# A change to a kernel

A Trainium2 kernel in raw Bass. Each change is traced through the code before it is run; then its result is given, and at the end why.

## The inputs

From the reference program:

~~~python
kernel_name = 'mk_cond_seq_d2_seqx_r8_5b48ae'
~~~

The reference program's inputs, by name, type and shape:

~~~text
x: float32 [32, 128, 128]
cond_1024: float32 [32, 128]
mask_BxSxSx11_ik0: int32 [32, 128, 128, 11]
L0_cond_W_mod: float32 [128, 768]
L0_cond_b_mod: float32 [768]
L0_cond_W_qkv: float32 [128, 3072]
L0_cond_W_out: float32 [1024, 128]
L0_cond_b_out: float32 [128]
L0_cond_W1: float32 [128, 512]
L0_cond_b1: float32 [512]
L0_cond_W2: float32 [512, 128]
L0_cond_b2: float32 [128]
L1_cond_W_self: float32 [128, 256]
L1_cond_b_self: float32 [128]
L1_cond_w_bias: float32 [11]
L1_cond_b_bias: float32 []
L1_cond_Wq: float32 [2, 128, 128]
L1_cond_bq: float32 [2, 128]
L1_cond_Wk: float32 [2, 128, 128]
L1_cond_bk: float32 [2, 128]
L1_cond_Wout: float32 [2, 16, 8, 128]
L1_cond_bout: float32 [2, 128]
~~~

## The kernel

This version passes the check below. Parts that the changes do not touch are left out, as marked.

~~~python
import numpy as np
import concourse.bass as bass
from concourse import mybir
from contextlib import ExitStack
B, T, D = 32, 128, 128
PAIRS = B // 2
HEADS, DH = 16, 64
INNER = HEADS * DH
CHUNKS = INNER // 128
MLP = 512
MCH = MLP // 128
EPS = 1e-5
# ... lines 13 to 20 left out
BM = 2 * NG
# ... lines 22 to 30 left out
class Programs:
    def __init__(self, sync=None, gpsimd=None, tensor=None, scalar=None, vector=None, **parts):
        self.sync, self.gpsimd, self.tensor, self.scalar, self.vector = sync, gpsimd, tensor, scalar, vector
        self.parts = parts
# ... lines 35 to 37 left out
def zero_wait(eng, s, value):
    if not isinstance(value, int) or value > 0:
        eng.wait_ge(s, value)
KEPT = 11
def setup_phase(nc, g, a, ctx):
    def sb(name, shape, dt=F32):
        return ctx.enter_context(nc.sbuf_tensor(name, shape, dt))
    def sem(name):
        return ctx.enter_context(nc.semaphore(name))
    cT = sb("cT_sb", [128, B])
# ... lines 48 to 57 left out
    col_ps = g.bank[0][:, 0:5 * B].rearrange("p (j b) -> p j b", j=5)
    row_ps = g.bank[1][0:B, 0:256].rearrange("p (j f) -> p j f", j=2)
    SPLIT = 512
    PARTS = 3 * INNER // SPLIT
    ORDER = (0, 2, 1, 3, 4, 5)
    cond_loaded = sem("cond_loaded")
    wmod_loaded = sem("wmod_loaded")
    wself_loaded = sem("wself_loaded")
    wqkv_loaded = [sem(f"wqkv_loaded{n}") for n in range(PARTS)]
    w1_loaded = sem("w1_loaded")
    small_loaded = sem("small_loaded")
    b_modT_loaded = sem("b_modT_loaded")
    rows_stored = sem("rows_stored")
    sig_exp = sem("sig_exp")
    silu_steps = sem("silu_steps")
    cols_ready = sem("cols_ready")
    rows_ready = sem("rows_ready")
    cols_saved = sem("cols_saved")
# ... lines 76 to 90 stand in the diff
        kept = [(g.w_out[:], a["w_out"].rearrange("(c p) f -> p c f", c=CHUNKS)),
                (g.b1T[:], a["b1T"]), (g.w2[:], a["w2"].rearrange("(c p) f -> p c f", c=MCH)),
                (g.gqk_w[:], a["gqkT"]), (g.gqk_b[:], a["gbT"]), (g.gout_w[:], a["w_goutT"]),
                (g.b_self[:], a["b_self"].partition_broadcast(128)),
                (g.b_gout[:], a["b_gout"].partition_broadcast(128)),
                (g.w_bias[:], a["w_bias"].partition_broadcast(128)),
                (g.b_bias[:], a["b_bias"].partition_broadcast(128)),
                (g.blockmask[:], a["blockmask"])]
        assert len(kept) == KEPT
        for dst, src in kept:
            sp.dma_start(dst, src).then_inc(g.kept_loaded, 16)
    def gpsimd(pool):
        pool.memset(g.ident[:], 0.0).then_inc(ident_steps, 1)
        pool.wait_ge(ident_steps, 1)
        pool.affine_select(out=g.ident[:], in_=g.ident[:], compare_op=ALU.not_equal, fill=1.0, base=0,
                           pattern=[[-1, 128]], channel_multiplier=1).then_inc(ident_steps, 1)
# ... lines 107 to 109 left out
        for dst, src in small:
            pool.dma_start(dst, src).then_inc(small_loaded, 16)
# ... lines 112 to 116 left out
    def scalar(act):
        act.wait_ge(cond_loaded, 16)
        act.activation(sigT[:], cT[:], ACT.Exp, scale=-1.0).then_inc(sig_exp, 1)
        for n in ORDER:
            act.wait_ge(wqkv_loaded[n], 16)
            cols = slice(n * SPLIT, (n + 1) * SPLIT)
            act.activation(g.wq_hi[:, cols], w_raw[:, cols], ACT.Copy,
                           scale=QSCALE if n < 2 else 1.0).then_inc(hi_ready, 1)
        act.wait_ge(w1_loaded, 16)
        act.activation(g.w1_hi[:], w1_raw[:], ACT.Copy).then_inc(hi_ready, 1)
    def make_silu(dve):
        dve.wait_ge(sig_exp, 1)
        dve.tensor_scalar(sigT[:], sigT[:], 1.0, None, ALU.add).then_inc(silu_steps, 1)
        dve.wait_ge(silu_steps, 1)
# ... lines 131 to 146 stand in the diff
        dve.tensor_copy(rows[:, 2, :], row_ps[:, 1, :]).then_inc(g.row_steps, 1)
        dve.wait_ge(g.row_steps, 2)
        dve.tensor_tensor(rows[:, 1, :], rows[:, 0, :], b_out[:], ALU.mult).then_inc(g.row_steps, 1)
    def split(dve, k):
        n = ORDER[k]
        cols = slice(n * SPLIT, (n + 1) * SPLIT)
        dve.wait_ge(hi_ready, k + 1)
        dve.scalar_tensor_tensor(out=g.wq_lo[:, cols], in0=w_raw[:, cols],
                                 scalar=QSCALE if n < 2 else 1.0,
                                 in1=g.wq_hi[:, cols].bitcast(F32),
                                 op0=ALU.mult, op1=ALU.subtract).then_inc(g.split_ready, 1)
    def split_w1(dve):
# ... lines 159 to 176 stand in the diff
    TS = T // PAIRS
    CELLS = BM + ROWCH * TS
    raw = g.early[:, 0:CELLS * L].bitcast(I32).rearrange("p (r l) -> p r l", l=L)
    val = g.early[:, CELLS * L:2 * CELLS * L].rearrange("p (r l) -> p r l", l=L)
    off = g.early[:, 0:PAIRS * BM]
    cells_loaded = sem("e_cells_loaded")
    cells_cast = sem("e_cells_cast")
    cells_summed = sem("e_cells_summed")
    cells_weighted = sem("e_cells_weighted")
    labels_summed = sem("e_labels_summed")
# ... lines 187 to 192 left out
    def sums_of(i, which):
        at = bass.ds(i * TS, TS) if not isinstance(i, int) else slice(i * TS, i * TS + TS)
        return g.sums[:, which].rearrange("p (j t) -> p j t", j=CELLS // TS)[:, :, at]
    def load(sp, i):
        toks = bass.ds(i * TS, TS) if not isinstance(i, int) else slice(i * TS, i * TS + TS)
        sp.dma_start(raw[:, 0:BM, :].rearrange("p r l -> p (r l)"),
                     adj_p[i][:, :, 0:NG, :].rearrange("b t m l -> t b (m l)")).then_inc(cells_loaded, 16)
        for c in range(ROWCH):
            dst = raw[:, BM + c * TS:BM + c * TS + TS, :].rearrange("p t l -> p (t l)")
            rows = g.adj[8 * c:8 * c + 8, 0:MAIN, toks, :] if c < 4 else g.adj[:, MAIN:NG, toks, :]
            sp.dma_start(dst, rows.rearrange("b m t l -> b m (t l)")).then_inc(cells_loaded, 16)
    def cast(act, i):
        act.wait_ge(cells_loaded, i * (16 * LOADS) + 16 * LOADS)
        zero_wait(act, labels_summed, i)
# ... lines 207 to 219 left out
    def turn_sums(pe):
        pe.wait_ge(labels_summed, PAIRS)
        for which in range(2):
            for c in range(ROWCH):
                last = pe.transpose(g.bank[which][:, c * T:c * T + T],
                                    g.sums[:, which, PAIRS * BM + c * T:PAIRS * BM + c * T + T], g.ident[:])
        last.then_inc(sums_turned, 1)
    def make_bias(dve):
        first = slice(0, PAIRS * BM)
# ... lines 229 to 233 left out
        dve.tensor_copy(g.sums[:, 0, first].rearrange("p (i j k) -> p i j k", i=PAIRS, k=TS),
                        off.rearrange("p (j i k) -> p i j k", i=PAIRS, k=TS)).then_inc(g.edges_made, 1)
    def make_turned_bias(dve):
        first = slice(0, PAIRS * BM)
        by_row = lambda t, m: t.rearrange("p (r m) -> p r m", m=m)
        from_rows = lambda bank: [(by_row(bank[:, 0:4 * T], MAIN), slice(0, MAIN)),
                                  (by_row(bank[:, 4 * T:5 * T], REST), slice(MAIN, NG))]
        dve.wait_ge(g.edges_made, 1)
        dve.wait_ge(sums_turned, 1)
        for src, at in from_rows(g.bank[0]):
# ... lines 244 to 246 left out
        for src, at in from_rows(g.bank[1]):
# ... lines 248 to 254 left out
def attention_phase(nc, g, ctx, setup, ffn, graph, edges):
    def sb(name, shape, dt=F32):
        return ctx.enter_context(nc.sbuf_tensor(name, shape, dt))
    def sem(name):
        return ctx.enter_context(nc.semaphore(name))
# ... lines 260 to 271 left out
    qk = g.wide[:].rearrange("p (c w b t) -> p c w b t", c=CHUNKS, w=2, b=2)
# ... lines 273 to 280 left out
    s_ps = [g.bank[n][:].rearrange("p (e j k) -> p e j k", e=2, j=4) for n in range(2)]
    t_ps = [g.bank[2][:, 512 * n:512 * n + 512] for n in range(2)]
    proj_ps = [g.bank[3][:, 512 * n:512 * n + 512] for n in range(2)]
# ... lines 284 to 295 left out
    proj_full = [sem(f"proj_full{n}") for n in range(2)]
    proj_saved = [sem(f"proj_saved{n}") for n in range(2)]
# ... lines 298 to 304 left out
    V1, XT, OUT, QK0, QK1, V0 = ((0, 1), 2, 3, (4, 5, 6, 7), (8, 9, 11, 12), (10, 13))
    TASKS = 14
    def in_body(i, k):
        if i < 0:
            return k not in V1 + (OUT,)
        if i == PAIRS:
            return k == OUT
        return k in V1 or (i > 0 if k == OUT else i < PAIRS - 1)
    def task_count(i, k):
        if not isinstance(i, int):
            return (i - 1) * (TASKS // 2) + task_count(1, k)
        done = [(j, t) for j in range(-1, i + 1) for t in range(k % 2, TASKS, 2) if in_body(j, t)]
        return sum(1 for task in done if task <= (i, k))
    def wait_saved(eng, i, k):
        eng.wait_ge(proj_saved[k % 2], task_count(i, k))
    def wait_bank(eng, i, k):
        zero_wait(eng, proj_saved[k % 2], task_count(i, k) - 1)
    def more(i, k):
# ... lines 323 to 329 stand in the diff
    def load_x(eng, i):
        eng.dma_start(x_in[:], g.x_p[i]).then_inc(x_loaded, 16)
    def load_residual(eng, i):
        for dst, src in ((x_gb, g.x_p[i]), (gate, g.rows_p[i][:, 0, :].partition_broadcast(128)),
                         (gate_b, g.rows_p[i][:, 1, :].partition_broadcast(128))):
            eng.dma_start(dst[:], src).then_inc(residual_loaded, 16)
    def sync(sp):
        def body(i):
            if more(i, 2):
                sp.wait_ge(xhat_ready, i * 2 + 4)
                load_x(sp, i + 2)
            if more(i, -1):
                wait_saved(sp, i, OUT)
                sp.dma_start(g.x1_p[i - 1], x1[:]).then_inc(x1_stored, 16)
                load_residual(sp, i)
# ... lines 345 to 350 stand in the diff
        load_x(sp, 1)
        setup.parts["wait_rows"](sp)
        load_residual(sp, 0)
        sp.wait_ge(g.split_ready, 6)
        edges.parts["load"](sp, 0)
        run_bodies(sp, body)
    def gpsimd(pool):
        def add_bias(i):
            pool.wait_ge(residual_loaded, i * 48 + 48)
            pool.tensor_tensor(x_gb[:], x_gb[:], gate_b[:], ALU.add).then_inc(x_gb_ready, 1)
        def rstd_of(i):
            pool.wait_ge(ln_stats_made, i * 4 + 4)
            pool.tensor_tensor(rstd[:], meanvar[:, :, 1], ln_const[:, 0], ALU.add).then_inc(ln_var_eps, 1)
            pool.wait_ge(ln_var_eps, i + 1)
            pool.tensor_tensor(rstd[:], rstd[:], ln_const[:, 1], ALU.pow).then_inc(ln_rstd_made, 1)
        def normalise(i, unit):
            par = unit % 2
            pool.wait_ge(rsum_ready, i * 4 + (unit + 1))
            for grp in range(2):
                heads = slice(4 * grp, 4 * grp + 4)
                pool.tensor_tensor(p[:, par, heads, :], p[:, par, heads, :],
                                   p_rsum[:, par, heads].unsqueeze(2).broadcast_to([128, 4, T]),
# ... lines 373 to 378 stand in the diff
                pool.wait_ge(x1_stored, i * 16)
            add_bias(i)
            normalise(i, 3)
            if more(i, 2):
                rstd_of(i + 2)
            if more(i, 1):
                normalise(i, 4)
        setup.gpsimd(pool)
        pool.memset(ln_const[:, 0], EPS).then_inc(ln_const_set, 1)
        pool.memset(ln_const[:, 1], -0.5).then_inc(ln_const_set, 1)
        pool.wait_ge(ln_const_set, 2)
        rstd_of(0)
# ... lines 391 to 397 stand in the diff
        wait_saved(pool, PAIRS, OUT)
        pool.dma_start(g.x1_p[PAIRS - 1], x1[:]).then_inc(g.x1_last_stored, 16)
    def tensor(pe):
        def turn_x(i):
            pe.wait_ge(xhat_ready, i * 2 + 4)
            wait_bank(pe, i, XT)
# ... lines 404 to 410 stand in the diff
                dst = proj_ps[k % 2][:, which * 256:which * 256 + 256]
# ... lines 412 to 417 stand in the diff
            wait_bank(pe, i, k)
            cols = slice(2 * INNER + half * 512, 2 * INNER + half * 512 + 512)
            toks = slice(b * T, b * T + T)
            dst = proj_ps[k % 2]
            pe.matmul(dst, xT_hi[:, toks], g.wq_hi[:, cols], start=True, stop=False)
            pe.matmul(dst, xT_hi[:, toks], g.wq_lo[:, cols], start=False, stop=False)
            pe.matmul(dst, xT_lo[:, toks], g.wq_hi[:, cols], start=False,
                      stop=True).then_inc(proj_full[k % 2], 1)
        def scores(i, unit, qk_body, qk_tasks):
# ... lines 427 to 429 left out
            zero_wait(pe, exp_done, i * 32 + (unit - 1) * 8)
            for j in range(4):
                for e in range(2):
                    rows = slice(64 * e, 64 * e + 64)
                    c = 4 * half + j
                    last = pe.matmul(s_ps[par][:, e, j, :], qk[rows, c, 0, b, :], qk[rows, c, 1, b, :],
                                     start=True, stop=True)
            last.then_inc(scores_ready, 1)
        def turn_p(i, unit, grp):
# ... lines 439 to 441 left out
            for m in range(4):
                last = pe.transpose(t_ps[grp][:, m * T:m * T + T], p[:, par, 4 * grp + m, :], g.ident[:])
            last.then_inc(turn_full[grp], 1)
        def probs_v(i, unit):
# ... lines 446 to 448 left out
            else:
                wait_saved(pe, i - 1, V0[b])
            pe.wait_ge(turn_saved[0], i * 8 + (2 * unit + 2))
            pe.wait_ge(turn_saved[1], i * 4 + (unit + 2))
            for j in range(4):
                for e in range(2):
                    head = 8 * half + 2 * j + e
                    last = pe.matmul(t_ps[0][64 * e:64 * e + 64, j * T:j * T + T],
                                     v[:, b, head * DH:head * DH + DH], pT[:, 2 * j + e, :],
                                     start=True, stop=True)
# ... lines 459 to 464 stand in the diff
                    last = pe.matmul(proj_ps[1][:, b * D:b * D + D], oT[:, b, c, :], g.w_out[:, c, :],
                                     start=(c == 0), stop=(c == CHUNKS - 1))
            last.then_inc(proj_full[1], 1)
        def body(i):
            nxt = more(i, 1)
            scores(i, 2, i - 1, QK1)
            turn_p(i, 0, 0)
            turn_p(i, 0, 1)
            project_v(i, V1[0], 1, 0)
            project_v(i, V1[1], 1, 1)
            if nxt:
                turn_x(i)
            probs_v(i, 0)
            if more(i, -1):
                project_out(i)
            scores(i, 3, i - 1, QK1)
            turn_p(i, 1, 0)
            if nxt:
                pe.wait_ge(xT_split, i * 2 + 4)
                project_qk(i, QK0[0])
            turn_p(i, 1, 1)
            if nxt:
                for k in QK0[1:]:
                    project_qk(i, k)
            probs_v(i, 1)
            if nxt:
                project_qk(i, QK1[0])
                scores(i, 4, i, QK0)
            turn_p(i, 2, 0)
            turn_p(i, 2, 1)
            if nxt:
                project_qk(i, QK1[1])
                project_v(i, V0[0], 0, 0)
            probs_v(i, 2)
            if nxt:
                scores(i, 5, i, QK0)
            turn_p(i, 3, 0)
            if nxt:
                project_qk(i, QK1[2])
            turn_p(i, 3, 1)
            if nxt:
                project_qk(i, QK1[3])
                project_v(i, V0[1], 0, 1)
            probs_v(i, 3)
# ... lines 509 to 519 stand in the diff
        project_v(-1, V0[0], 0, 0)
        pe.wait_ge(g.row_steps, 2)
        scores(0, 1, -1, QK0)
# ... lines 523 to 530 stand in the diff
        def save(i, k, dst):
            act.wait_ge(proj_full[k % 2], task_count(i, k))
            act.activation(dst, proj_ps[k % 2], ACT.Copy).then_inc(proj_saved[k % 2], 1)
        def save_qk(i, k):
            c = (QK0 + QK1).index(k)
            save(i, k, qk[:, c].rearrange("p w b t -> p (w b t)"))
        def save_v(i, k, half, b):
            save(i, k, v[:, b, half * 512:half * 512 + 512])
        def save_turned(i, unit):
            act.wait_ge(turn_full[1], i * 4 + (unit + 1))
# ... lines 541 to 550 left out
        def body(i):
            nxt = more(i, 1)
            save_turned(i, 0)
            save_v(i, V1[0], 1, 0)
            save_v(i, V1[1], 1, 1)
            exps(i, 2, 0, 8)
            edges.parts["cast"](act, i)
            if nxt:
                save_qk(i, QK0[0])
            save_turned(i, 1)
            if nxt:
                save_qk(i, QK0[1])
            exps(i, 3, 0, 2)
            if nxt:
                save_qk(i, QK0[2])
            exps(i, 3, 2, 2)
            if nxt:
                save_qk(i, QK0[3])
            exps(i, 3, 4, 4)
            if nxt:
                save_qk(i, QK1[0])
            save_turned(i, 2)
            if nxt:
                save_qk(i, QK1[1])
                exps(i, 4, 0, 4)
                save_v(i, V0[0], 0, 0)
                exps(i, 4, 4, 4)
                save_qk(i, QK1[2])
            save_turned(i, 3)
            if not nxt:
                ffn.parts["load_gelu"](act)
            if nxt:
                exps(i, 5, 0, 2)
                save_qk(i, QK1[3])
                exps(i, 5, 2, 6)
                save_v(i, V0[1], 0, 1)
        setup.scalar(act)
# ... lines 588 to 598 stand in the diff
            dve.wait_ge(x_loaded, i * 16 + 16)
            for b in range(2):
                dve.bn_stats(stats[:, b, :], x_in[:, b, :]).then_inc(ln_stats_made, 1)
        def ln_aggregate():
            for b in range(2):
                dve.bn_aggr(meanvar[:, b, :], stats[:, b, :]).then_inc(ln_stats_made, 1)
        def ln_apply(i):
            dve.wait_ge(ln_rstd_made, i + 1)
            for b in range(2):
                dve.tensor_scalar(xhat[:, b, :], x_in[:, b, :], meanvar[:, b, 0:1], rstd[:, b:b + 1],
                                  ALU.subtract, ALU.mult).then_inc(xhat_ready, 1)
        def modulate(i):
            dve.tensor_copy(shsc[:], g.modT[:, bass.ds(i * 2 + 2, 2), 0:2]
                            if not isinstance(i, int) else g.modT[:, 2 * i + 2:2 * i + 4, 0:2]
                            ).then_inc(shsc_ready, 1)
            dve.wait_ge(shsc_ready, i + 2)
            dve.wait_ge(proj_full[0], task_count(i, XT))
            xT = proj_ps[0][:, 0:2 * T]
# ... lines 617 to 619 left out
            last.then_inc(proj_saved[0], 1)
# ... lines 621 to 624 left out
        def row_max(i, unit):
            par = unit % 2
            dve.wait_ge(scores_ready, i * 4 + (unit + 1))
            dve.tensor_reduce(out=neg_max[:, par, :].rearrange("p (e j) -> p e j", e=2), in_=s_ps[par],
                              op=ALU.max, axis=AX.X, negate=True).then_inc(max_ready, 1)
        def invert_sums(i, unit):
            par = unit % 2
            dve.wait_ge(exp_done, i * 32 + (8 * unit + 8))
            dve.reciprocal(p_rsum[:, par, :], p_sum[:, par, :]).then_inc(rsum_ready, 1)
# ... lines 634 to 641 left out
        def residual(i):
            flat = lambda t: t[:].rearrange("p b f -> p (b f)")
            dve.wait_ge(x_gb_ready, i)
            dve.wait_ge(proj_full[1], task_count(i, OUT))
            out = proj_ps[1][:, 0:2 * D]
            dve.tensor_tensor(out, out, flat(gate), ALU.mult).then_inc(gated, 1)
            dve.wait_ge(gated, i)
            dve.tensor_tensor(flat(x1), out, flat(x_gb), ALU.add).then_inc(proj_saved[1], 1)
        def body(i):
            nxt, second_next = more(i, 1), more(i, 2)
            row_max(i, 2)
            invert_sums(i, 1)
            save_turned(i, 0)
            if nxt:
                modulate(i)
            edges.parts["sum_cells"](dve, i)
            if more(i, -1):
                residual(i)
            save_oT(i, 0)
            invert_sums(i, 2)
            row_max(i, 3)
            save_turned(i, 1)
            edges.parts["sum_labels"](dve, i)
            save_oT(i, 1)
            if second_next:
                ln_moments(i + 2)
            invert_sums(i, 3)
            if nxt:
                row_max(i, 4)
            if second_next:
                dve.wait_ge(ln_stats_made, i * 4 + 10)
            save_turned(i, 2)
            if second_next:
                ln_aggregate()
            save_oT(i, 2)
            if not nxt:
                ffn.parts["moments_first"](dve)
            if nxt:
                row_max(i, 5)
                invert_sums(i, 4)
            save_turned(i, 3)
            if second_next:
                ln_apply(i + 2)
            save_oT(i, 3)
# ... lines 686 to 713 stand in the diff
        residual(PAIRS)
    return Programs(sync=sync, gpsimd=gpsimd, tensor=tensor, scalar=scalar, vector=vector)
def step_from(s, k):
    return Step(s.half + (s.par + k) // 2, (s.par + k) % 2)
def more(s, k):
    return not isinstance(s.n, int) or 0 <= s.n + k < PAIRS
def at(s, n):
    return isinstance(s.n, int) and s.n == n
def ffn_phase(nc, g, ctx, graph, edges):
    def sb(name, shape, dt=F32):
        return ctx.enter_context(nc.sbuf_tensor(name, shape, dt))
    def sem(name):
        return ctx.enter_context(nc.semaphore(name))
# ... lines 727 to 745 left out
    hid_ps = [g.bank[n][:].rearrange("p (c t) -> p c t", c=MCH) for n in range(2)]
    turn_ps = g.bank[2][:, 0:2 * T]
    back_ps = g.bank[2][:, 512:512 + 2 * D]
    out_ps = [g.bank[3][:, 512 * n:512 * n + 2 * T] for n in range(2)]
# ... lines 750 to 769 left out
    def run_bodies(eng, body, start_graph):
        for n in range(-1, 4):
            body(Step(n // 2, n % 2))
        with eng.Fori(2, PAIRS // 2 - 2) as r:
            body(Step(r, 0))
            body(Step(r, 1))
        for n in range(PAIRS - 4, PAIRS + 2):
            if n == PAIRS + 1 and start_graph:
                start_graph(eng)
            body(Step(n // 2, n % 2))
    def sync(sp):
        def load_x(s):
            sp.dma_start(x_in[:, s.par], g.x1_p[s.n]).then_inc(x_loaded[s.par], 16)
        def body(s):
            if more(s, 4):
                sp.wait_ge(xhat_ready, step_from(s, 2).n * 2 + 2)
                load_x(step_from(s, 4))
# ... lines 787 to 789 left out
        sp.wait_ge(g.x1_stored, (PAIRS - 1) * 16)
# ... lines 791 to 804 left out
        def body(s):
            if more(s, 2) and not at(s, -1):
                rstd_of(step_from(s, 2))
            if more(s, -2):
                store(step_from(s, -2))
                if more(s, 0):
                    load_res(s)
# ... lines 812 to 821 left out
    def tensor(pe):
        def turn(s):
            pe.wait_ge(xhat_ready, s.n * 2 + 2)
            zero_wait(pe, modulated, s.n)
            for b in range(2):
                last = pe.transpose(turn_ps[:, b * T:b * T + T], xhat[:, b, :], g.ident[:])
            last.then_inc(turned, 1)
        def hidden(s, first):
            if first == 0:
                pe.wait_ge(xT_split, s.n * 2 + 2)
            for c in range(first, first + 2):
                dst, cols = hid_ps[s.par][:, c, :], slice(c * 128, c * 128 + 128)
                pe.matmul(dst, g.w1_hi[:, cols], xT_hi[:], start=True, stop=False)
                pe.matmul(dst, g.w1_hi[:, cols], xT_lo[:], start=False, stop=False)
                last = pe.matmul(dst, g.w1_lo[:, cols], xT_hi[:], start=False, stop=True)
            last.then_inc(hid_full, 1)
        def output(s):
            pe.wait_ge(gelu_done, s.n * 4 + 4)
            zero_wait(pe, gated, s.n - 1)
# ... lines 841 to 844 left out
        def turn_back(s):
            pe.wait_ge(gated, s.n + 1)
            zero_wait(pe, x2_ready, s.n)
            for b in range(2):
                last = pe.transpose(back_ps[:, b * D:b * D + D], gatedT[:, b, :], g.ident[:])
            last.then_inc(turned_back, 1)
        def body(s):
            if more(s, 0):
                hidden(s, 0)
            if more(s, 1):
                turn(step_from(s, 1))
            if more(s, 0):
                hidden(s, 2)
            if at(s, PAIRS):
                output(step_from(s, -1))
                turn_back(step_from(s, -2))
                return
            if more(s, -2):
                turn_back(step_from(s, -2))
            if more(s, -1):
                output(step_from(s, -1))
        def start_graph(pe):
            pe.wait_ge(gated, PAIRS - 1)
            graph.parts["turn_first"](pe)
            pe.wait_ge(gelu_done, PAIRS * 4)
            edges.parts["turn_sums"](pe)
            graph.parts["features_first"](pe)
        run_bodies(pe, body, start_graph)
    def load_table(act, func, inc):
        act.wait_ge(g.kept_loaded, KEPT * 16)
        act.activation(table_seen[:], g.b1T[:, 0:1], func).then_inc(inc, 1)
    def scalar(act):
# ... lines 877 to 881 left out
        def modulate(s):
            act.wait_ge(mod_cols_ready, s.n + 1)
            act.wait_ge(turned, s.n + 1)
            zero_wait(act, xT_split, s.n * 2)
# ... lines 886 to 889 left out
        def gate(s):
            act.wait_ge(gate_cols_ready, s.n + 1)
            act.wait_ge(out_full, s.n + 1)
            zero_wait(act, turned_back, s.n)
# ... lines 894 to 897 left out
        def body(s):
            if more(s, 0):
                gelu(s, 0)
            if more(s, 1):
                modulate(step_from(s, 1))
            if more(s, 0):
                gelu(s, 2)
            if at(s, PAIRS - 1):
                load_table(act, ACT.Exp, tables_loaded)
            if more(s, -1):
                gate(step_from(s, -1))
        run_bodies(act, body, graph.parts["save_first"])
    def vector(dve, part=None):
# ... lines 911 to 923 left out
        def copy_cols(dst, s, ready):
            at = bass.ds(s.n * 2, 2) if not isinstance(s.n, int) else slice(2 * s.n, 2 * s.n + 2)
            dve.tensor_copy(dst[:, s.par], g.modT[:, at, :]).then_inc(ready, 1)
        def split(s):
            flat = xT[:].rearrange("p b t -> p (b t)")
            dve.wait_ge(modulated, s.n + 1)
            zero_wait(dve, hid_full, s.n * 2)
# ... lines 931 to 933 left out
        def residual(s):
            flat = lambda t: t[:, s.par].rearrange("p b f -> p (b f)")
            dve.wait_ge(res_loaded[s.par], s.half * 16 + 16)
            zero_wait(dve, x2_stored[s.par], s.half * 16)
            dve.wait_ge(turned_back, s.n + 1)
            dve.tensor_tensor(flat(x2), back_ps, flat(x_res), ALU.add).then_inc(x2_ready, 1)
        def body(s):
            if more(s, 2) and not at(s, -1):
                moments(step_from(s, 2))
            if more(s, 1) and not at(s, -1):
                copy_cols(mod_cols, step_from(s, 1), mod_cols_ready)
            if more(s, -1):
                copy_cols(gate_cols, step_from(s, -1), gate_cols_ready)
            if more(s, -2):
                residual(step_from(s, -2))
            if more(s, 1):
                split(step_from(s, 1))
            if more(s, 2):
                normalise(step_from(s, 2))
        if part == "moments":
            moments(Step(0, 0))
            return
        if part == "normalise":
# ... lines 957 to 960 left out
        run_bodies(dve, body, graph.parts["self_first"])
# ... lines 962 to 965 left out
def graph_phase(nc, g, ctx, edges):
    def sb(name, shape, dt=F32):
        return ctx.enter_context(nc.sbuf_tensor(name, shape, dt))
    def sem(name):
        return ctx.enter_context(nc.semaphore(name))
    def sems(name):
        return [sem(f"{name}{n}") for n in range(2)]
    HC = 128 // NG
# ... lines 974 to 1002 left out
    aff_ps = [g.bank[n][:].rearrange("p (d c) -> p d c", d=2)[:, :, 0:HM]
              .rearrange("p d (h m) -> p d h m", h=GH) for n in range(2)]
    out_ps = [g.bank[n][:, 0:2 * GH * GW].rearrange("p (d h v) -> p d h v", d=2, h=GH) for n in range(2)]
    wT_ps = [g.bank[2][:, 512 * n:512 * n + GCH * T] for n in range(2)]
    misc_ps = [g.bank[3][:, 512 * (1 - n):512 * (1 - n) + 512] for n in range(2)]
# ... lines 1008 to 1031 left out
    K, XT, Q, SELF, V, SELFT = (0, 1, 2, 3, (4, 6), 5)
    PER_PAIR = (4, 3)
    def task_count(s, k):
        return s.n * PER_PAIR[k % 2] + (k // 2 + 1)
    def wait_saved(eng, s, k):
        eng.wait_ge(misc_saved[k % 2], task_count(s, k))
    def wait_full(eng, s, k):
        eng.wait_ge(misc_full[k % 2], task_count(s, k))
        return misc_ps[k % 2], misc_saved[k % 2]
    def wait_free(eng, s, k):
        zero_wait(eng, misc_saved[k % 2], task_count(s, k) - 1)
        return misc_ps[k % 2], misc_full[k % 2]
    def run_bodies(eng, body, start=-1):
        for n in range(start, 4):
            body(Step(n // 2, n % 2))
        with eng.Fori(2, PAIRS // 2 - 2) as r:
            body(Step(r, 0))
            body(Step(r, 1))
        for n in range(PAIRS - 4, PAIRS + 1):
# ... lines 1051 to 1054 left out
    def bias_at(s, b):
        at = s.n * BM + b * NG
        return slice(at, at + NG) if isinstance(s.n, int) else bass.ds(at, NG)
    def mask_values(pool):
        pool.memset(v_mask[:], 1.0).then_inc(mask_steps, 1)
        pool.wait_ge(mask_steps, 1)
        steps = 1
        for c in range(GCH):
            heads = min(HC, GH - c * HC)
            part = v_mask[:, c * HC:c * HC + heads, :]
            for base, mult, step_h in ((0, 1, -NG), (NG - 1, -1, NG)):
                pool.affine_select(out=part, in_=part, compare_op=ALU.is_ge, fill=0.0, base=base,
                                   pattern=[[step_h, heads], [0, GD]], channel_multiplier=mult
                                   ).then_inc(mask_steps, 1)
                steps += 1
                pool.wait_ge(mask_steps, steps)
    def set_constants(dve):
        dve.wait_ge(g.kept_loaded, KEPT * 16)
# ... lines 1073 to 1079 left out
    def sync(sp):
# ... lines 1081 to 1084 left out
        def body(s):
            if more(s, 4):
                done = step_from(s, 2)
                sp.wait_ge(self_add_ready, done.n * 2 + 2)
                load(step_from(s, 4))
# ... lines 1090 to 1092 left out
        for n in range(2):
            sp.wait_ge(g.x2_stored[n], PAIRS // 2 * 16)
        body(Step(-1, 0))
        run_bodies(sp, body)
    def gpsimd(pool):
# ... lines 1098 to 1110 left out
        def add_output_bias(s):
            zero_wait(pool, o_added, s.n * 2 - 2)
# ... lines 1113 to 1120 left out
        def body(s):
            if more(s, 1):
                block_keys(step_from(s, 1), 0)
                block_keys(step_from(s, 1), 1)
            if more(s, -1):
                sum_outputs(step_from(s, -1))
            if more(s, 1):
                add_output_bias(step_from(s, 1))
            if more(s, -1):
                store(step_from(s, -1))
                if more(s, 1):
                    load_res(step_from(s, 1))
# ... lines 1133 to 1138 left out
        for n in range(2):
            pool.wait_ge(y_stored[n], PAIRS // 2 * 16)
    def tensor(pe, part=None):
        def turn_x(s):
            pe.wait_ge(x_loaded[s.par], s.half * 16 + 16)
            bank, full = wait_free(pe, s, XT)
            for b in range(2):
                last = pe.transpose(bank[:, b * T:b * T + T], x_in[:, s.par, b, :], g.ident[:])
            last.then_inc(full, 1)
        def self_features(s):
            bank, full = wait_free(pe, s, SELF)
            for b in range(2):
                last = pe.matmul(bank[:, b * D:b * D + D], xT[:, b * T:b * T + T], g.w_self[:, 0, :],
                                 start=True, stop=True)
            last.then_inc(full, 1)
        def turn_self(s):
            bank, full = wait_free(pe, s, SELFT)
            for b in range(2):
                last = pe.transpose(bank[:, b * T:b * T + T], self_nat[:, s.par, b, :], g.ident[:])
            last.then_inc(full, 1)
        def keys(s):
            wait_saved(pe, s, SELFT)
            bank, full = wait_free(pe, s, K)
            for d in range(2):
                last = pe.matmul(bank[:, d * BM:d * BM + BM], g.gqk_w[:, 2 + d, :],
                                 selfT[:, :, 0:NG], start=True, stop=True)
            last.then_inc(full, 1)
        def queries(s):
            bank, full = wait_free(pe, s, Q)
            for d in range(2):
                last = pe.matmul(bank[:, d * 2 * T:d * 2 * T + 2 * T], g.gqk_w[:, d, :],
                                 selfT[:].rearrange("p b t -> p (b t)"), start=True, stop=True)
            last.then_inc(full, 1)
        def values(s, b):
            pe.wait_ge(kv6_ready, s.n + 1)
            bank, full = wait_free(pe, s, V[b])
            pe.matmul(bank[0:KC, 0:2 * GH * GD], kvT6[:, b].rearrange("p h m -> p (h m)"),
                      g.gout_w[:].rearrange("p d v -> p (d v)"), start=True, stop=True).then_inc(full, 1)
        def affinity(s, b):
# ... lines 1178 to 1180 left out
            zero_wait(pe, o_ready, unit_count(s, b) - 2)
# ... lines 1182 to 1185 left out
        def turn_w(s, b):
            pe.wait_ge(exp_done, unit_count(s, b))
            for d in range(2):
                zero_wait(pe, wT_saved[d], unit_count(s, b) - 1)
                flat = w[:, b, d].rearrange("p h m -> p (h m)")
                for c in range(GCH):
                    rows = min(KC, HM - c * KC)
                    last = pe.transpose(wT_ps[d][0:rows, c * T:c * T + T], flat[:, c * KC:c * KC + rows],
                                        g.ident[:])
                last.then_inc(wT_full[d], 1)
        def weights_v(s, b):
            wait_saved(pe, s, V[b])
            for d in range(2):
                pe.wait_ge(wT_saved[d], unit_count(s, b))
                for c in range(GCH):
                    rows = min(KC, HM - c * KC)
                    heads = slice(c * HC, c * HC + rows // NG)
# ... lines 1203 to 1207 left out
        def body(s):
            here, nxt, second = more(s, 0), more(s, 1), more(s, 2)
            if nxt:
                keys(step_from(s, 1))
            if here:
                turn_w(s, 0)
                affinity(s, 1)
            if nxt:
                queries(step_from(s, 1))
            if second:
                turn_x(step_from(s, 2))
            if here:
                weights_v(s, 0)
            if nxt:
                values(step_from(s, 1), 0)
            if second:
                self_features(step_from(s, 2))
            if here:
                turn_w(s, 1)
            if nxt:
                affinity(step_from(s, 1), 0)
                values(step_from(s, 1), 1)
            if second:
                turn_self(step_from(s, 2))
            if here:
                weights_v(s, 1)
        if part == "turn":
            turn_x(zero)
            return
        if part == "features":
# ... lines 1238 to 1242 left out
    def scalar(act, first=False):
# ... lines 1244 to 1259 left out
        def save_k(s):
            zero_wait(act, k_block_ready, s.n * 2)
# ... lines 1262 to 1279 left out
        def body(s):
            here, nxt, second = more(s, 0), more(s, 1), more(s, 2)
            if nxt:
                save_k(step_from(s, 1))
            if here:
                save_wT(s, 0)
            if nxt:
                copy_keys(step_from(s, 1))
            if nxt:
                save_q(step_from(s, 1))
            if second:
                save_xT(step_from(s, 2))
            if here:
                weights(s, 1)
            if here:
                save_wT(s, 1)
            if second:
                save_selfT(step_from(s, 2))
            if nxt:
                weights(step_from(s, 1), 0)
# ... lines 1300 to 1305 left out
    def vector(dve, first=False):
# ... lines 1307 to 1319 left out
        def save_self(s):
            dve.wait_ge(self_add_ready, s.n * 2 + 2)
            zero_wait(dve, self_b_ready, s.n - 1)
# ... lines 1323 to 1325 left out
        def save_v(s, b):
            src, saved = wait_full(dve, s, V[b])
            dve.tensor_tensor(v_block[:, s.par, b, :, :, 0:GD],
                              src[0:KC, 0:2 * GH * GD].rearrange("p (d h v) -> p d h v", d=2, h=GH),
                              v_mask[:].unsqueeze(1).broadcast_to([KC, 2, GH, GD]), ALU.mult).then_inc(saved, 1)
# ... lines 1331 to 1343 left out
        def invert_sums(s, b):
            dve.wait_ge(out_full, unit_count(s, b))
            dve.reciprocal(r_sum[:, b], out_ps[b][:, :, :, GD]).then_inc(r_sum_ready, 1)
# ... lines 1347 to 1351 left out
        def finish(s):
            dve.wait_ge(o_added, s.n * 2 + 2)
            dve.wait_ge(res_loaded[s.par], s.half * 16 + 16)
            zero_wait(dve, y_stored[s.par], s.half * 16)
# ... lines 1356 to 1358 left out
        def body(s):
            here, nxt, second = more(s, 0), more(s, 1), more(s, 2)
            if more(s, -1):
                invert_sums(step_from(s, -1), 1)
                save_out(step_from(s, -1), 1)
            if here:
                add_bias(s, 1)
                shift_scores(s, 1)
            if second:
                sum_rows(step_from(s, 2))
            if here:
                invert_sums(s, 0)
            if nxt:
                save_v(step_from(s, 1), 0)
            if second:
                find_nonzero(step_from(s, 2))
            if here:
                save_out(s, 0)
            if second:
                add_self_terms(step_from(s, 2))
                save_self(step_from(s, 2))
            if nxt:
                add_bias(step_from(s, 1), 0)
                save_v(step_from(s, 1), 1)
                shift_scores(step_from(s, 1), 0)
            if more(s, -1):
                finish(step_from(s, -1))
        if first:
# ... lines 1387 to 1389 left out
            edges.parts["make_bias"](dve)
            save_self(zero)
            edges.parts["make_turned_bias"](dve)
# ... lines 1393 to 1395 left out
    return Programs(sync=sync, gpsimd=gpsimd, tensor=tensor, scalar=scalar, vector=vector, mask_values=mask_values,
                    set_constants=set_constants,
                    turn_first=lambda pe: tensor(pe, "turn"), features_first=lambda pe: tensor(pe, "features"),
                    save_first=lambda act: scalar(act, True), self_first=lambda dve: vector(dve, True))
def build(nc, a):
    with ExitStack() as ctx:
        def sb(name, shape, dt=F32):
            return ctx.enter_context(nc.sbuf_tensor(name, shape, dt))
# ... lines 1404 to 1412 left out
        g.ident = sb("ident", [128, 128])
        g.modT = sb("modT", [128, B, COLS])
        g.wq_hi = sb("w_qkv_hi", [128, 3 * INNER], F32R)
# ... lines 1416 to 1430 left out
        g.kept_loaded = ctx.enter_context(nc.semaphore("kept_loaded"))
        g.row_steps = ctx.enter_context(nc.semaphore("row_steps"))
        g.split_ready = ctx.enter_context(nc.semaphore("split_ready"))
# ... lines 1434 to 1437 left out
        g.sums = sb("edge_sums", [128, 2, PAIRS * BM + ROWCH * T])
        g.edges_made = ctx.enter_context(nc.semaphore("edges_made"))
        g.wide = sb("wide", [128, CHUNKS * 2 * 2 * T])
        g.bank = [ctx.enter_context(nc.psum_tensor(f"banks{n}", [128, 1024], F32)) for n in range(4)]
        setup = setup_phase(nc, g, a, ctx)
# ... lines 1443 to 1445 left out
        attention = attention_phase(nc, g, ctx, setup, ffn, graph, edges)
# ... lines 1447 to 1472 left out
def kernel(**inputs):
# ... lines 1474 to 1481 left out
    laid = {
        "x": t["x"], "cT": t["cond_1024"].T, "mask": t["mask_BxSxSx11_ik0"],
# ... lines 1484 to 1505 left out
~~~

## The check

Each version is built for the chip and then run in the instruction-level simulator with its race detector on. The run must end, and the outputs must be finite and agree with the reference within bounds. A version can fail by a data race, a semaphore race, a deadlock, NaN or inf, wrong values, a read of memory that it has not written, or a refusal by the build. The simulator fills memory that was never written with NaN and refuses most reads of bytes that still belong to an earlier tile. The race detector takes semaphore waits and drains, with what follows from them, as order. Queue order serves between TensorE's matmuls and transposes, except in the row-tile case below; on another engine it does not order a compute instruction's write after an earlier compute instruction's read, whatever the distance. It also counts as data races, when nothing orders them, two engines on one PSUM bank and 32-partition quadrant, reads included; two matmuls from different row tiles of one tiling mode into one bank and quadrant; and two Pool instructions in which different Q7 cores both read or both write the same 16 partitions, the cores being counted from each operand's start partition. A wait on an engine's compute instruction covers its earlier compute instructions. Most reads of SBUF or PSUM bytes last written under another tensor's name are refused, padding included.

## Change 1, to the kernel above

~~~diff
--- before.py
+++ after.py
@@ -76,15 +76,17 @@
     hi_ready = sem("hi_ready")
     ident_steps = sem("ident_steps")
     COL_OF = (0, 1, 3, 4, 5)
+    WARM = 16
     ROW_OF = 2
+    def load_condition(sp):
+        sp.dma_start(cT[:], a["cT"]).then_inc(cond_loaded, 16)
     def sync(sp):
-        sp.dma_start(cT[:], a["cT"]).then_inc(cond_loaded, 16)
         sp.dma_start(w_mod[:], a["w_mod"].rearrange("p (j f) -> p j f", j=6)).then_inc(wmod_loaded, 16)
         sp.dma_start(b_modT[:], a["b_modT"]).then_inc(b_modT_loaded, 16)
         for n in ORDER:
             sp.dma_start(w_raw[:, n * SPLIT:(n + 1) * SPLIT],
                          a["w_qkv"][:, n * SPLIT:(n + 1) * SPLIT]).then_inc(wqkv_loaded[n], 16)
-            if n == 0:
+            if n == ORDER[2]:
                 sp.dma_start(g.w_self[:],
                              a["w_selfT"].rearrange("(j p) f -> p j f", j=2)).then_inc(wself_loaded, 16)
         sp.dma_start(w1_raw[:], a["w1"]).then_inc(w1_loaded, 16)
@@ -131,16 +133,18 @@
         dve.reciprocal(siluT[:], sigT[:]).then_inc(silu_steps, 1)
         dve.wait_ge(silu_steps, 2)
         dve.tensor_tensor(siluT[:], siluT[:], cT[:], ALU.mult).then_inc(silu_steps, 1)
-    def save_columns(dve):
+    def save_columns(dve, part):
         dve.wait_ge(cols_ready, 1)
         dve.wait_ge(b_modT_loaded, 16)
-        for n, j in enumerate(COL_OF):
+        for n, j in list(enumerate(COL_OF))[part]:
             last = dve.tensor_scalar(g.modT[:, :, n], col_ps[:, n, :], b_modT[:, j:j + 1],
                                      float(n in (1, 3)), ALU.add, ALU.add)
         last.then_inc(cols_saved, 1)
+    def wait_first_columns(dve):
         dve.wait_ge(cols_saved, 1)
     def save_rows(dve):
         dve.wait_ge(small_loaded, 16 * 3)
+        dve.wait_ge(cols_saved, 2)
         dve.tensor_scalar(g.modT[:, :, 5], g.modT[:, :, 4], b2T[:], None, ALU.mult)
         dve.wait_ge(rows_ready, 1)
         dve.tensor_tensor(rows[:, 0, :], row_ps[:, 0, :], b_gate[:], ALU.add).then_inc(g.row_steps, 1)
@@ -159,18 +163,25 @@
         dve.wait_ge(hi_ready, PARTS + 1)
         dve.tensor_tensor(g.w1_lo[:], w1_raw[:], g.w1_hi[:].bitcast(F32), ALU.subtract).then_inc(g.split_ready, 1)
     def tensor(pe):
+        pe.wait_ge(ident_steps, 2)
+        for n in range(WARM):
+            pe.matmul(g.bank[2][:, 0:128], g.ident[:], g.ident[:], start=True, stop=True)
         pe.wait_ge(silu_steps, 3)
         pe.wait_ge(wmod_loaded, 16)
         for n, j in enumerate(COL_OF):
             last = pe.matmul(col_ps[:, n, :], w_mod[:, j, :], siluT[:], start=True, stop=True)
         last.then_inc(cols_ready, 1)
+    def make_rows(pe):
         pe.matmul(row_ps[:, 0, :], siluT[:], w_mod[:, ROW_OF, :], start=True, stop=True)
         pe.wait_ge(wself_loaded, 16)
         pe.matmul(row_ps[:, 1, :], cT[:], g.w_self[:, 1, :], start=True, stop=True).then_inc(rows_ready, 1)
-        pe.wait_ge(ident_steps, 2)
+    def wait_columns(pe):
+        pe.wait_ge(cols_saved, 2)
     return Programs(sync=sync, gpsimd=gpsimd, tensor=tensor, scalar=scalar, store_rows=store_rows, wait_rows=wait_rows,
                     make_silu=make_silu, save_columns=save_columns, save_rows=save_rows, split=split,
-                    split_w1=split_w1)
+                    split_w1=split_w1, make_rows=make_rows,
+                    wait_columns=wait_columns, wait_first_columns=wait_first_columns,
+                    load_condition=load_condition)
 def edge_phase(nc, g, ctx):
     def sem(name):
         return ctx.enter_context(nc.semaphore(name))
@@ -323,7 +334,8 @@
         return not isinstance(i, int) or 0 <= i + k < PAIRS
     def run_bodies(eng, body):
         body(0)
-        with eng.Fori(1, PAIRS - 2) as i:
+        body(1)
+        with eng.Fori(2, PAIRS - 2) as i:
             body(i)
         body(PAIRS - 2)
         body(PAIRS - 1)
@@ -345,6 +357,7 @@
             if more(i, 1):
                 edges.parts["wait_raw_free"](sp, i + 1)
                 edges.parts["load"](sp, i + 1)
+        setup.parts["load_condition"](sp)
         load_x(sp, 0)
         setup.sync(sp)
         sp.wait_ge(xhat_ready, 2)
@@ -373,6 +386,8 @@
                                    ALU.mult).then_inc(p_ready, 1)
         def body(i):
             normalise(i, 1)
+            if isinstance(i, int) and i == 0:
+                pool.wait_ge(g.kept_loaded, KEPT * 16)
             edges.parts["weigh"](pool, i)
             normalise(i, 2)
             if more(i, -1):
@@ -391,7 +406,6 @@
         rstd_of(1)
         setup.parts["store_rows"](pool)
         normalise(0, 0)
-        pool.wait_ge(g.kept_loaded, KEPT * 16)
         run_bodies(pool, body)
         ffn.parts["rstd_first"](pool)
         graph.parts["mask_values"](pool)
@@ -404,7 +418,7 @@
             for b in range(2):
                 last = pe.transpose(proj_ps[0][:, b * T:b * T + T], xhat[:, b, :], g.ident[:])
             last.then_inc(proj_full[0], 1)
-        def project_qk(i, k):
+        def project_qk(i, k, split_steps=(0, 0)):
             c = (QK0 + QK1).index(k)
             wait_bank(pe, i, k)
             for which in range(2):
@@ -412,6 +426,7 @@
                 cols = slice(which * INNER + c * 128, which * INNER + c * 128 + 128)
                 pe.matmul(dst, g.wq_hi[:, cols], xT_hi[:], start=True, stop=False)
                 pe.matmul(dst, g.wq_hi[:, cols], xT_lo[:], start=False, stop=False)
+                zero_wait(pe, g.split_ready, split_steps[which])
                 last = pe.matmul(dst, g.wq_lo[:, cols], xT_hi[:], start=False, stop=True)
             last.then_inc(proj_full[k % 2], 1)
         def project_v(i, k, half, b):
@@ -459,6 +474,9 @@
             last.then_inc(turn_full[0], 1)
         def project_out(i):
             wait_bank(pe, i, OUT)
+            if isinstance(i, int) and i == 1:
+                pe.wait_ge(g.kept_loaded, KEPT * 16)
+                pe.wait_ge(g.split_ready, 7)
             pe.wait_ge(turn_saved[0], i * 8 + 1)
             for b in range(2):
                 for c in range(CHUNKS):
@@ -509,11 +527,12 @@
         setup.tensor(pe)
         turn_x(-1)
         pe.wait_ge(xT_split, 2)
-        pe.wait_ge(g.split_ready, 2)
-        for k in QK0:
+        project_qk(-1, QK0[0], split_steps=(1, 2))
+        for k in QK0[1:]:
             project_qk(-1, k)
-        pe.wait_ge(g.split_ready, 4)
-        project_qk(-1, QK1[0])
+        setup.parts["make_rows"](pe)
+        project_qk(-1, QK1[0], split_steps=(3, 4))
+        setup.parts["wait_columns"](pe)
         scores(0, 0, -1, QK0)
         project_qk(-1, QK1[1])
         pe.wait_ge(g.split_ready, 5)
@@ -523,8 +542,6 @@
         project_qk(-1, QK1[2])
         project_qk(-1, QK1[3])
         project_v(-1, V0[1], 0, 1)
-        pe.wait_ge(g.kept_loaded, KEPT * 16)
-        pe.wait_ge(g.split_ready, 7)
         run_bodies(pe, body)
         project_out(PAIRS)
     def scalar(act):
@@ -588,11 +605,8 @@
         for k in QK0 + QK1[:2]:
             save_qk(-1, k)
         exps(0, 0, 0, 8)
-        save_v(-1, V0[0], 0, 0)
-        save_qk(-1, QK1[2])
         save_qk(-1, QK1[3])
         exps(0, 1, 0, 8)
-        save_v(-1, V0[1], 0, 1)
         run_bodies(act, body)
     def vector(dve):
         def ln_moments(i):
@@ -686,28 +700,37 @@
         for n in range(2):
             dve.memset(neg_max[:], 0.0).then_inc(turn_saved[n], 1)
             dve.wait_ge(turn_saved[n], 1)
+        def save_first(k, dst):
+            dve.wait_ge(proj_full[k % 2], task_count(-1, k))
+            dve.tensor_copy(dst, proj_ps[k % 2]).then_inc(proj_saved[k % 2], 1)
         part = setup.parts
         part["make_silu"](dve)
         ln_moments(0)
         dve.wait_ge(ln_stats_made, 2)
         ln_aggregate()
         ln_apply(0)
-        part["save_columns"](dve)
-        part["split"](dve, 0)
+        part["save_columns"](dve, slice(0, 2))
+        part["wait_first_columns"](dve)
         modulate(-1)
-        for k in range(1, 4):
+        for k in range(2):
+            part["split"](dve, k)
+        part["save_columns"](dve, slice(2, 5))
+        for k in range(2, 4):
             part["split"](dve, k)
         part["save_rows"](dve)
         part["split"](dve, 4)
         ln_moments(1)
+        row_max(0, 0)
         dve.wait_ge(ln_stats_made, 6)
         ln_aggregate()
+        save_first(V0[0], v[:, 0, 0:512])
         part["split"](dve, 5)
+        row_max(0, 1)
+        save_first(QK1[2], qk[:, (QK0 + QK1).index(QK1[2])].rearrange("p w b t -> p (w b t)"))
+        invert_sums(0, 0)
+        ln_apply(1)
+        save_first(V0[1], v[:, 1, 0:512])
         part["split_w1"](dve)
-        row_max(0, 0)
-        ln_apply(1)
-        row_max(0, 1)
-        invert_sums(0, 0)
         run_bodies(dve, body)
         ffn.parts["normalise_first"](dve)
         graph.parts["set_constants"](dve)
~~~

### Trace

1. Hunks in order.
 - Setup: the cT load moves into `load_condition`, issued on sp before `load_x(sp, 0)`. The w_self load moves to `n == ORDER[2]`.
 - `save_columns` takes a slice and increments `cols_saved` twice. `save_rows` waits for 2.
 - `setup.tensor`: 16 warm matmuls on `g.bank[2][:, 0:128]`. The `ident_steps` wait moves to the front. The row matmuls go to `make_rows` (bank[1]); `wait_columns` is new.
 - `run_bodies` of attention peels body 1.
 - Pool's `kept_loaded` wait moves into body 0.
 - `project_qk` gains `split_steps`, waited on before its third matmul. `project_out` at i == 1 waits for `kept_loaded` and `split_ready` 7.
 - PE prologue: `pe.wait_ge(g.split_ready, 2)` and `4` go, replaced by `split_steps`.
 - ACT drops three saves; DVE gains them as `save_first`. DVE's prologue order changes.

2. Load order: does anything lose its cT wait? ACT waits on `cond_loaded` 16 before Exp, DVE's silu waits on `sig_exp`, and PE waits on `silu_steps` 3. `make_rows` reads cT later on that queue. The w_self load still precedes the `wself_loaded` wait. Closed.

3. Warm matmuls: `ident_steps` reaches 2 after the memset and affine_select, and PE waits for 2. The target is the first 2 KiB bank of bank[2], which is `t_ps[0]`. Later writers there are TensorE, and the readers in the attention phase follow `turn_full[0]`. Each has start=True and a full 128-row tile. Closed.

4. Columns: col_ps is bank[0][:, 0:160]. DVE writes modT columns 0 and 1, `cols_saved` becomes 1, and it waits for 1 before `modulate(-1)`, which reads columns 0:2. The second part (n = 2, 3, 4) takes it to 2. `scores(0, 0)` overwrites bank[0] only after `wait_columns` (2). `save_rows` reads column 4 after 2. The two increments are on one engine, in order. Closed.

5. Rows: `make_rows` writes bank[1], partitions 0 to 31, while DVE may read bank[0]: a different bank. DVE waits for `rows_ready` 1. `scores(0, 1)` on bank[1] follows `row_steps` 2, after both row_ps reads. DVE waits on `rows_ready` before `split(dve, 4)`; PE reaches `make_rows` after QK0, needing the first two splits only. No cycle.

6. The split waits: which write did the removed `pe.wait_ge(g.split_ready, 2)` order? `split(dve, k)` does `dve.wait_ge(hi_ready, k + 1)` and then writes `g.wq_lo`, incrementing `split_ready`. So `split_ready` 2 covered lo for parts 0 and 2, and through DVE also ACT's `act.activation(g.wq_hi[:, cols], ...)` for both parts. PE has no printed wait on `hi_ready` of its own.

7. The new first call is `project_qk(-1, QK0[0], split_steps=(1, 2))`, so k = 4, c = 0. For which = 0, cols are 0:128, part 0. The order is:
`pe.matmul(dst, g.wq_hi[:, cols], xT_hi[:], start=True, stop=False)`
`pe.matmul(dst, g.wq_hi[:, cols], xT_lo[:], ...)`
`zero_wait(pe, g.split_ready, split_steps[which])`
then the wq_lo matmul. The first two read `g.wq_hi` before the wait. For which = 1, cols are 1024:1152, part 2, and the hi reads come after only `split_ready` >= 1, which implies `hi_ready` 1, while part 2 is hi number 2.

8. Does an earlier PE wait carry `hi_ready`? The waits before it are:
 - `ident_steps` 2 (Pool).
 - `silu_steps` 3: DVE, after `sig_exp`, which ACT increments before any hi activation.
 - `wmod_loaded`: DMA.
 - `xhat_ready` 2: `ln_apply(0)`, which waits on Pool's `ln_rstd_made`.
 - `xT_split` 2: `modulate(-1)`.
 - wait_bank(-1, 4): even tasks up to 4 in body -1 are 2 and 4, count 2, so `proj_saved[0]` >= 1, the increment of `modulate`.
In the new DVE order, `modulate(-1)` comes before `for k in range(2): part["split"](dve, k)`, and the first DVE wait on `hi_ready` is in split 0. So `modulate` finishing says nothing of `hi_ready`. The left-out lines of `modulate` work on xT; the verdict takes the printed waits. `rstd_of` is printed in full and waits on DVE statistics only.

9. Could ACT's queue order help? ACT's `save_qk` for -1 follows `setup.scalar`, so a wait on `proj_saved` from an ACT save covers all hi writes. For QK0[1], k = 5: odd tasks up to 5 in body -1 are 5 alone (1 and 3 are excluded), so the count is 1 and the wait is 0; but PE has by then passed `split_ready` 2, which covers parts 0 and 2. For QK1[0], k = 8, count 4, the wait is `proj_saved[0]` >= 3, whose increments after the first are ACT saves, so part 1 is covered. Only QK0[0] lacks cover: its `proj_saved[0]` >= 1 is DVE's. ACT's hi writes for parts 0 and 2 and PE's first reads are thus unordered, on two engines. The Trainium skill's overview says engines run in parallel and meet only through semaphores.

10. Remaining places. Could the saves on two engines cross? Even lane: XT by DVE, then 4, 6, 8 by ACT, then V0[0] = 10 and 12 by `save_first`. Each save waits on `proj_full` at its own count, and PE issues the next task only after the preceding save through wait_bank. Odd lane: 5, 7, 9, 11 by ACT, 13 by DVE, in the same fashion. ACT's `save_qk(-1, QK1[3])` is k = 12, and QK1[2] is 11, so the lanes are permuted from the names, yet each stays counted. Operands are legal, as DVE may read PSUM.

11. `kept_loaded`: Pool's wait now follows `normalise(0, 1)`, before `weigh`. PE's first `project_out` is at i = 1, in the peeled body, which precedes the loop. Its `split_ready` 7 comes from `split_w1` before DVE's bodies. Closed.

12. Ranking: the unguarded `g.wq_hi` reads exist on every schedule as a missing order. If PE also arrives before the ACT write, the bytes would be unwritten, but that depends on DMA timing. The forecast is a data race between ACT's hi activation and the first `project_qk` matmuls.

Verdict before the run: it fails with a data race (chance of passing: 8 in 100).

### Result

The version failed with a data race.

~~~text
RaceCondition: Single-core race (core 0)
READ(w_qkv_hi) without proper synchronization with prior op WRITE(w_qkv_hi) which is Activation instruction #2, but this READ is only synchronized with Activation instructions through #1.
Prior Instruction I-3208 : ACT Activation wait:S[wqkv_loaded0]>=16 out=[dt.float32r@w_qkv_hi_set:[[3072, 128], [1, 512]]] in=[dt.float32@early_set:[[3072, 128], [1, 512]], 0, 0.125, 0] func=ActivationFunctionType.Copy  update:S[hi_ready]++1
Current Instruction I-876 :  PE Matmult wait:S[proj_saved0]>=1 out=[dt.float32@banks3_set:[[1024, 128], [1, 256]]] in=[dt.float32r@xT_hi_set:[[256, 128], [1, 256]], dt.float32r@w_qkv_hi_set:[[3072, 128], [1, 128]]] start_tensor_calc=True stop_tensor_calc=False tile_size=(128, 128) tile_position=(0, 0) 
~~~

## Trying a fix

Steps 6 to 9 found this fault: PE's read of `w_qkv_hi` has only `proj_saved0` >= 1, DVE's `modulate` increment, while ACT's write of part 0 increments `hi_ready`. A repair must order both halves; waiting on `hi_ready` also leaves the hi products ahead of the `split_ready` waits.

~~~diff
--- before.py
+++ after.py
@@ -176,4 +176,6 @@
         pe.wait_ge(wself_loaded, 16)
         pe.matmul(row_ps[:, 1, :], cT[:], g.w_self[:, 1, :], start=True, stop=True).then_inc(rows_ready, 1)
+    def wait_hi(pe, count):
+        zero_wait(pe, hi_ready, count)
     def wait_columns(pe):
         pe.wait_ge(cols_saved, 2)
@@ -182,5 +184,5 @@
                     split_w1=split_w1, make_rows=make_rows,
                     wait_columns=wait_columns, wait_first_columns=wait_first_columns,
-                    load_condition=load_condition)
+                    load_condition=load_condition, wait_hi=wait_hi)
 def edge_phase(nc, g, ctx):
     def sem(name):
@@ -425,4 +427,5 @@
                 dst = proj_ps[k % 2][:, which * 256:which * 256 + 256]
                 cols = slice(which * INNER + c * 128, which * INNER + c * 128 + 128)
+                setup.parts["wait_hi"](pe, split_steps[which])
                 pe.matmul(dst, g.wq_hi[:, cols], xT_hi[:], start=True, stop=False)
                 pe.matmul(dst, g.wq_hi[:, cols], xT_lo[:], start=False, stop=False)
~~~

Hi writes and splits both follow `ORDER`, so counts 1 and 2 name parts 0 and 2, and 3 and 4 name parts 1 and 3. ACT's hi writes wait for no PE work, so the new waits add no cycle. Later calls pass 0 and stand behind those waits. The remaining risk is a second fault in the reordered DVE prologue or in buffers that left-out lines may share; the printed counts of the moved saves agree. Chance of passing: 84 in 100.

The patched version passed the check.

The run confirms that, with the `hi_ready` waits in, the check finds no further fault in the changed prologue; the patched version was not run on a chip. The patch cures the fault and gives up no part of the change. Counts 3 and 4 in QK1[0] add no order, since `proj_saved[0]` >= 3 there already rests on an ACT save behind every hi write. The forecast left open what left-out lines might share.

## Why change 1 failed

The deciding rule is the check's: semaphore waits, with what follows from them, are order between engines. Before the change `pe.wait_ge(g.split_ready, 2)` carried ACT's writes to PE through DVE's own wait on `hi_ready`. The Trainium skill's architecture overview calls unsynchronized access to the same memory a real hazard. A chip could therefore multiply stale bytes; not run.

The trace in hindsight. The forecast was right. Steps 6 to 9 decided it.

Step 10 is false in "then V0[0] = 10 and 12 by `save_first`" and "5, 7, 9, 11 by ACT, 13 by DVE". Task 12 is QK1[3], which ACT keeps saving with `save_qk(-1, QK1[3])`. Task 11 is QK1[2], which DVE now saves with `save_first`. The ordering conclusion still stands, because each save waits for its own `proj_full` count and `wait_bank` holds PE's next task in a lane until the save before it.

Step 8 says that `rstd_of` waits on DVE statistics only; it also waits on `ln_var_eps`, which Pool itself increments, and that carries no hi write of ACT. Step 8 left lines of `modulate` unseen; the message's "through #1" settles that doubt. The part 2 read of step 7 was a second gap in the same call; the patched version closes it with `wait_hi` at 2.

To carry over. When a wait is moved later or split to let work start early, list every buffer whose writer it covered indirectly.
